# A change to a kernel

A Trainium2 kernel in raw Bass. Each change is traced through the code before it is run; then its result is given, and at the end why.

## The inputs

From the reference program:

~~~python
kernel_name = 'mk_metaformer_d1_conv_nchw512_582b3a'
~~~

The reference program's inputs, by name, type and shape:

~~~text
x: float32 [8, 512, 64, 64]
L0_conv_bias: float32 [512]
L0_conv_up_filter: float32 [12]
L0_conv_down_filter: float32 [12]
L0_ffn_gate_w: float32 [64, 512]
L0_ffn_gate_b: float32 [64]
L0_ffn_w1: float32 [64, 512, 256]
L0_ffn_w3: float32 [64, 512, 256]
L0_ffn_w2: float32 [64, 256, 512]
~~~

## The kernel

This version passes the check below. Parts that the changes do not touch are left out, as marked.

~~~python
import numpy as np
import concourse.bass as bass
import concourse.mybir as mybir
F32 = mybir.dt.float32
F16 = mybir.dt.float16
ALU = mybir.AluOpType
ACT = mybir.ActivationFunctionType
AX = mybir.AxisListType
P = 128
H = W = 64
UP = 138
MAIN = 128
REM = UP - MAIN
REMP = 16
VW = MAIN + REMP
TAPS = 12
TAIL = 5
CG = 8
JG = CG // 2
# ... lines 20 to 25 stand in the diff
def conv_phase(nc, x, bias, bias_cols, consts, out, scratch=()):
    from contextlib import ExitStack
    NI, C = x.shape[0], x.shape[1]
    G = C // CG
    NG = NI * G
    PAIRS = C // 2
    RING = 2 * PAIRS
# ... lines 33 to 38 stand in the diff
        def ps(name, shape):
            return ctx.enter_context(nc.psum_tensor(name, shape, F32))
        def sem(name):
            return ctx.enter_context(nc.semaphore(name))
        cw = {}
        shapes = {k: v.shape[1] for k, v in consts.items()}
        at = dict(zip(shapes, np.cumsum([0] + list(shapes.values())).tolist()))
        stage = sb("c_stage", [P, sum(shapes.values())])
        scaled = sb("c_scaled", [P, max(shapes.values())])
        for k, n in shapes.items():
            cw[k] = [sb(f"c_{k}_{q}", [P, n], F16) for q in ("hi", "lo")]
        up1 = [t[:, 0:2 * VW] for t in cw["up_rows"]]
# ... lines 51 to 56 left out
        corner_mask = cw["corner_mask"][0][:]
        ones_rows = cw["bias_ones"][0][:]
        pick_rows = cw["bias_pick"][0][:]
        bias_row = sb("bias_row", [P, C], F16)
        bias_col = sb("bias_col", [P, G], F16)
        b_row = sb("b_row", [P, C])
        b_col = sb("b_col", [P, G])
# ... lines 64 to 84 stand in the diff
        v_ps = ps("v_ps", [P, 2, 512])
        z_ps = ps("z_ps", [P, 3, 512])
        w_ps = ps("w_ps", [P, 512])
        r_ps = ps("r_ps", [P, 512])
# ... lines 89 to 138 stand in the diff
        block = ctx.enter_context(nc.Block())
        @block.sync
# ... lines 141 to 147 stand in the diff
                    sp.sem_inc(s_pass, 1)
                wait(sp, s_ld[s], (m - s) * 8)
# ... lines 150 to 164 stand in the diff
                    sp.dma_start(out_v[bass.ds(k * JG, JG)].rearrange("a p w -> p a w"),
                                 ob[:, u % 2]).then_inc(s_st[u % 2], 16)
            for m in range(AHEAD):
# ... lines 168 to 175 stand in the diff
                    for s in range(2):
                        load(i * 2 + s + AHEAD, s, False)
                        stores(i * 2 + s)
            if LOADS > 2 * LPI:
                with sp.Fori(fresh // 2, (LOADS - AHEAD) // 2) as i:
                    for s in range(2):
                        load(i * 2 + s + AHEAD, s, True)
                        stores(i * 2 + s)
            with sp.Fori(max(0, LOADS - AHEAD), LOADS) as c:
                stores(c)
# ... lines 186 to 245 stand in the diff
            for k, t in consts.items():
                act.dma_start(stage[:, at[k]:at[k] + shapes[k]], t).then_inc(s_const, 16)
            act.wait_ge(s_zero, 2)
# ... lines 249 to 314 stand in the diff
                dve.tensor_scalar(scaled[:, 0:n], stage[:, at[k]:at[k] + n], scale.get(k, 1.0), None, ALU.mult).then_inc(s_cv, 1)
                dve.wait_ge(s_cv, 3 * i + 1)
                dve.tensor_copy(cw[k][0][:], scaled[:, 0:n]).then_inc(s_cv, 1)
                dve.wait_ge(s_cv, 3 * i + 2)
                if k == "average":
                    dve.tensor_copy(average[:], scaled[:, 0:n]).then_inc(s_cv, 1)
                else:
                    dve.tensor_tensor(cw[k][1][:], scaled[:, 0:n], cw[k][0][:], ALU.subtract).then_inc(s_cv, 1)
                dve.wait_ge(s_cv, 3 * i + 3)
            n = 3 * len(shapes)
            dve.wait_ge(s_bias, 64)
            for src, dst in ((b_row, bias_row), (b_col, bias_col)):
                dve.tensor_scalar(src[:], src[:], -(2.0 ** 0.5), None, ALU.mult).then_inc(s_cv, 1)
                dve.wait_ge(s_cv, n + 1)
                dve.tensor_copy(dst[:], src[:]).then_inc(s_cv, 1)
# ... lines 330 to 355 stand in the diff
                dve.tensor_copy(st[:, 0:1, :], mom[:, 0:1, :]).then_inc(s_momr, 1)
                dve.tensor_tensor(mom[:, 0, :], mom[:, 0, :], mom[:, 0, :], ALU.mult).then_inc(s_momr, 1)
                dve.wait_ge(s_momr, 4 * n + 3)
                dve.tensor_tensor(mom[:, 1, :], mom[:, 1, :], mom[:, 0, :], ALU.subtract).then_inc(s_momr, 1)
                dve.wait_ge(s_momr, 4 * n + 4)
# ... lines 361 to 411 stand in the diff
            def mm(dst, a, b, first=False):
                return pe.matmul(dst, a, b, start=first, stop=False, skip_group_check=True)
            def split(dst, a, b, first=False):
                mm(dst, a[0], b[0], first)
# ... lines 416 to 431 stand in the diff
                              start=True, stop=False, skip_group_check=True)
                    for i in range(nmain):
                        ch = 3 * c + i
                        jp, jj, cp = ch // 4, ch // 2 % 2, ch % 2
                        m = split(z_ps[:, c, i * UP:(i + 1) * UP], [t[:, s, cp * MAIN:(cp + 1) * MAIN, jp] for t in VD],
                                  [t[:, jj, :] for t in up2])
                    if c == 2:
                        mm(z_ps[:, c, 2 * UP:3 * UP], pick_rows,
                           bias_col[:, bass.ds(g % G, 1)].broadcast_to([P, UP]))
                        for jj in range(2):
# ... lines 442 to 452 stand in the diff
                split(w_ps[:].rearrange("p (c h) -> p c h", c=CG)[:, :, H - TAIL:H],
                      [t[:, s, CG, 0:MAIN] for t in ZD], dn3r)
                split(r_ps[0:CG * REM, 0:H], [t[:, s].rearrange("p c r -> p (c r)") for t in ZT], dn3, True)
                split(r_ps[0:CG * REM, H - TAIL:H],
                      [t[:, s].rearrange("p c r -> p (c r)") for t in ZC], dn3c).then_inc(s_wmm, 1)
            def cols_down(g, s):
                pe.wait_ge(s_wl, 2 * g + 2)
                wait(pe, s_ob, g)
                for j in range(JG):
                    split(o_ps[:, j * W:(j + 1) * W], [t[:, s, 2 * j * H:(2 * j + 2) * H] for t in WD], dn4, j == 0)
                ov = o_ps[:, 0:JG * W].rearrange("p (j w) -> p j w", j=JG)
                for cp in range(2):
                    m = split(ov[64 * cp:64 * cp + 64, :, W - TAIL:W], [t[:, s, :] for t in RD],
# ... lines 466 to 481 stand in the diff
            pe.wait_ge(s_cv, 3 * len(shapes) + 6)
            over_groups(pe, lead, boundary)
def conv_layouts(up, down):
    u = np.zeros((UP, H), up.dtype)
    for t in range(TAPS):
        for h in range(H):
            u[2 * h + t, h] = up[t]
    d = np.zeros((H, UP), down.dtype)
# ... lines 490 to 494 left out
    a = np.zeros((2, H, 2 * VW), up.dtype)
    b = np.zeros((2, W, 2, UP), up.dtype)
    for q in range(2):
        a[q, :, q * MAIN:(q + 1) * MAIN] = ut[:, :MAIN]
        a[q, :, 2 * MAIN + q * REMP:2 * MAIN + q * REMP + REM] = ut[:, MAIN:]
# ... lines 500 to 502 left out
    c["down_main"] = dt[:MAIN].copy()
    c["down_main_neg"] = dt[:MAIN].copy()
    blk = np.zeros((2, 2, REMP, 2, CG, TAIL), down.dtype)
    cor = np.zeros((2, 2, REMP, 2, TAIL), down.dtype)
    mask = np.zeros((2, 2, REMP, 2, CG, REM), np.float32)
    pick = np.zeros((P, 2, 2, REMP, 2), np.float32)
    for jj in range(2):
        for jp in range(2):
            for cp in range(2):
                ch = 4 * jp + 2 * jj + cp
                blk[jj, cp, :REM, jp, ch] = dt[MAIN:, H - TAIL:]
                cor[jj, cp, :REM, jp] = dt[MAIN:, H - TAIL:]
                mask[jj, cp, :, jp, ch] = 1
                pick[ch, jj, cp, :, jp] = 1
                pick[32 + ch, jj, cp, :, jp] = 1
    c["down_tail_block"] = blk.reshape(P, -1)
    c["down_tail_corner"] = cor.reshape(P, -1)
    cols = np.zeros((P, 2, JG, TAIL), down.dtype)
    for ch in range(CG):
        cols[ch * REM:(ch + 1) * REM, ch % 2, ch // 2] = dt[MAIN:, H - TAIL:]
    c["down_tail_cols"] = cols.reshape(P, -1)
    c["corner_mask"] = mask.reshape(P, -1)
    c["bias_pick"] = pick.reshape(P, -1)
    ones = np.zeros((P, P), np.float32)
    ones[0] = ones[32] = 1
    c["bias_ones"] = ones
    return c
# ... lines 530 to 536 stand in the diff
GROUPS, PICK_GROUPS, TOPK = 8, 4, 8
ROUTE_SCALE = 2.5
WSCALE = 64.0
CAP = 1024
# ... lines 541 to 543 left out
class Steps:
    def __init__(self, eng, sem):
        self.eng, self.sem, self.j, self.base = eng, sem, 0, 0
# ... lines 547 to 552 left out
    def sync(self, settle=False):
        self.eng.wait_ge(self.sem, self.base + self.j)
        if settle:
            self.eng.sem_inc(self.passed, 1)
    def end(self):
        assert self.j == self.per, (self.j, self.per)
def over_pairs(eng, flags, images, per_image, pair):
# ... lines 560 to 566 left out
def route_phase(nc, out, gate_wt, gate_b, consts, xtok, xrows, slots, flags, executed):
    from contextlib import ExitStack
    U32, I32 = mybir.dt.uint32, mybir.dt.int32
    NI, C = out.shape[0], out.shape[1]
# ... lines 571 to 573 left out
    E = gate_wt.shape[1]
# ... lines 575 to 579 left out
    with ExitStack() as ctx:
        def sb(name, shape, dt=F32):
            return ctx.enter_context(nc.sbuf_tensor("r_" + name, shape, dt))
        def ps(name, shape):
            return ctx.enter_context(nc.psum_tensor("r_" + name, shape, F32))
        def sem(name):
            return ctx.enter_context(nc.semaphore("r_" + name))
        xs = sb("xs", [P, 2, KC, TOK])
        xt = sb("xt", [P, 2, TB, C])
        xn = sb("xn", [P, TB, C])
# ... lines 590 to 604 left out
        pos, over, slot = (sb(n, [P, TB, E]) for n in ("pos", "over", "slot"))
# ... lines 606 to 622 left out
        s_xt, s_sd, s_xh, s_sg = sem("xt_copied"), sem("std"), sem("x_hi"), sem("scores")
        s_flag, s_pass = sem("flag_set"), sem("pass")
# ... lines 625 to 643 left out
        def batches(eng, body):
            eng.wait_ge(s_prep, 7)
            for b in range(2):
                body(b, b)
                wait(eng, s_flag, b)
            def pair(i):
                for s in range(2):
                    b = i * 2 + s
                    go = eng.value_load(flags[0:1, bass.ds(b, 1)], min_val=0, max_val=1)
                    with eng.If(go):
                        body(b, s)
                        eng.wait_ge(s_flag, b)
                        eng.sem_inc(s_pass, 1)
            over_pairs(eng, flags, NI, BPI, pair)
        @block.vector
        def _(dve):
# ... lines 660 to 669 left out
            dve.tensor_scalar(limit[:], first_slot, float(CAP), None, ALU.add).then_inc(s_prep, 1)
# ... lines 671 to 675 left out
            def body(b, s):
# ... lines 677 to 691 left out
                wait(dve, s_xh, b)
                for i in range(TB):
                    at["xn"] = d.did(dve.tensor_scalar(xn[:, i], xt[:, s, i], mv[:, i, 0:1], rstd[:, i:i + 1],
                                                       ALU.subtract, ALU.mult))
# ... lines 696 to 700 left out
                dve.wait_ge(s_xh, b + 1)
# ... lines 702 to 762 left out
                dve.tensor_scalar(executed[:], executed[:], 1.0, None, ALU.add).then_inc(s_ii, 1)
                wait(dve, s_flag, b)
                dve.sem_inc(s_pass, 1)
# ... lines 766 to 779 left out
                if not isinstance(b, int):
                    before = dve.value_load(issued[0:1, s:s + 1], min_val=16, max_val=NB * 16 * TB * TOPK)
                    dve.wait_ge(s_sc[s], before)
                    dve.sem_inc(s_pass, 1)
                    dve.wait_ge(s_ranks, b - 1)
                    dve.sem_inc(s_pass, 1)
# ... lines 786 to 797 left out
        def _(sp):
            sp.dma_start(gw[:], gate_wt.rearrange("(k p) e -> p k e", p=P)).then_inc(s_in, 16)
            sp.dma_start(gb[:], gate_b.rearrange("(a e) -> a e", a=1).broadcast_to([P, E])).then_inc(s_in, 16)
# ... lines 801 to 808 left out
            def body(b, s):
                wait(sp, s_t, b)
                if not isinstance(b, int):
                    sp.sem_inc(s_pass, 1)
# ... lines 813 to 821 left out
        def _(pool):
            pool.wait_ge(s_init, 16)
            def body(b, s):
                pool.wait_ge(s_dd, b * DSTEPS + at["done"])
                pool.sem_inc(s_pass, 1)
# ... lines 827 to 833 left out
                pool.sem_inc(s_ranks, 1)
            batches(pool, body)
        @block.scalar
        def _(act):
            def body(b, s):
                act.wait_ge(s_t, b + 1)
                wait(act, s_stx[s], (b - s) * 8)
                act.activation(xt[:, s], t_ps[:], ACT.Copy).then_inc(s_xt, 1)
                act.wait_ge(s_dd, b * DSTEPS + at["ve"])
                act.activation(sd[:], ve[:], ACT.Sqrt).then_inc(s_sd, 1)
                act.wait_ge(s_dd, b * DSTEPS + at["xn"])
                wait(act, s_str[s], (b - s) * 8)
                act.activation(hi_part(s), xn[:], ACT.Copy).then_inc(s_xh, 1)
# ... lines 847 to 889 left out
        def _(sp):
# ... lines 891 to 895 left out
            sp.sem_inc(s_pass, 1)
        @block2.gpsimd
        def _(pool):
            for s in range(2):
                n = pool.value_load(issued[0:1, s:s + 1], min_val=16, max_val=NB * 16 * TB * TOPK)
                pool.wait_ge(s_sc[s], n)
                pool.sem_inc(s_pass, 1)
def route_consts(T, E):
    p = np.arange(P)
    before = (p[:, None] < p[None, :]).astype(np.float32)
# ... lines 906 to 908 left out
        before, np.ones((P, P), np.float32), np.eye(P, dtype=np.float32),
        np.broadcast_to(np.arange(E) * CAP + 1.0, (P, E)).astype(np.float32),
        (p[:, None] + P * np.arange(TB)[None, :]).astype(np.float32),
        empty.astype(np.float32)], axis=1)
def expert_phase(nc, w1, w3, w2, ident, slots, xrows, xtok):
    from contextlib import ExitStack
    U32 = mybir.dt.uint32
    E, C, M = w1.shape
    KC, MC = C // P, M // P
# ... lines 918 to 923 left out
    with ExitStack() as ctx:
        def sb(name, shape, dt=F32):
            return ctx.enter_context(nc.sbuf_tensor("e_" + name, shape, dt))
        def ps(name, shape):
            return ctx.enter_context(nc.psum_tensor("e_" + name, shape, F32))
        def sem(name):
            return ctx.enter_context(nc.semaphore("e_" + name))
# ... lines 931 to 937 left out
        xt = [sb(f"xt_{q}", [P, 2, KC, CAP], F16) for q in ("hi", "lo")]
        wf = [sb(f"{n}_f", [P, KC, M]) for n in ("w1", "w3")] + [sb("w2_f", [P, MC, C])]
        wh = [[sb(f"{n}_{q}", [P, 2, C * M // P], F16) for q in ("hi", "lo")] for n in ("w1", "w3", "w2")]
        silu = sb("silu", [P, 2, HALF])
        hf = sb("h", [P, 2, HALF])
        h16 = [sb(f"h_{q}", [P, 2, MC, CAP], F16) for q in ("hi", "lo")]
# ... lines 944 to 954 left out
        s_ymm, s_ye, s_yo, s_pass = sem("y_mm"), sem("y_even"), sem("y_odd"), sem("pass")
# ... lines 956 to 967 left out
        def _(sp):
# ... lines 969 to 978 left out
            def step(e, s):
# ... lines 980 to 983 left out
        def _(pool):
            def gather(e, s):
# ... lines 986 to 993 left out
                pool.sem_inc(s_pass, 1)
# ... lines 995 to 1001 left out
            def step(e, s):
# ... lines 1003 to 1009 left out
                for t in range(NT):
                    pool.wait_ge((s_ye, s_yo)[t % 2], e * (NT // 2) + t // 2 + 1)
                    pool.sem_inc(s_pass, 1)
                    pool.indirect_dma_start(xtok, bass.IndirectOffsetOnAxis(ap=scatter_ids[:, s, t:t + 1], axis=0),
                                            yb[:, s, t], None, compute_op=ALU.add).then_inc(s_sc[s], 16)
# ... lines 1015 to 1018 left out
        def _(act):
            def w_hi(e, s, j):
# ... lines 1021 to 1026 left out
                act.activation(wh[j][0][:, s], wf[j][:].rearrange("p k m -> p (k m)"), ACT.Copy,
                               scale=WSCALE).then_inc(s_whi, 1)
            def x_hi(e, s, n):
# ... lines 1030 to 1032 left out
                act.activation(xt[0][:, s, n % KC, n // KC * HALF:(n // KC + 1) * HALF], x_ps[:, 0],
                               ACT.Copy).then_inc(s_xhi, 1)
            def step(e, s):
                o = 1 - s
                for u in range(UNITS):
                    act.wait_ge(s_hmm, e * (2 * UNITS) + 2 * u + 1)
                    wait(act, s_hf, e * UNITS + u - 1)
                    act.activation(silu[:, u % 2], h_ps[:, u % 2, 0], ACT.Silu, scale=1 / WSCALE).then_inc(s_silu, 1)
# ... lines 1041 to 1045 left out
                    act.activation(h16[0][:, s, u % MC, u // MC * HALF:(u // MC + 1) * HALF], hf[:, u % 2],
                                   ACT.Copy).then_inc(s_hhi, 1)
# ... lines 1048 to 1051 left out
                for t in range(0, NT, 2):
                    act.wait_ge(s_ymm, e * NT + t + 1)
                    act.activation(yb[:, s, t], y_ps[:, 0], ACT.Copy, scale=wcol[:, s, t:t + 1]).then_inc(s_ye, 1)
# ... lines 1055 to 1060 left out
        def _(dve):
            def w_lo(e, s, j):
                dve.wait_ge(s_whi, 3 * e + j + 1)
                dve.scalar_tensor_tensor(out=wh[j][1][:, s], in0=wf[j][:].rearrange("p k m -> p (k m)"),
                                         scalar=WSCALE, in1=wh[j][0][:, s], op0=ALU.mult,
                                         op1=ALU.subtract).then_inc(s_wlo, 1)
# ... lines 1067 to 1071 left out
            def weight_col(e, s):
# ... lines 1073 to 1076 left out
                dve.tensor_copy(wcol[:, s].unsqueeze(2), rows[:, s, :, bass.ds(e + C, 1)]).then_inc(s_wc, 1)
            def step(e, s):
# ... lines 1079 to 1081 left out
                for u in range(UNITS):
# ... lines 1083 to 1087 left out
                    dve.scalar_tensor_tensor(out=hf[:, u % 2], in0=h_ps[:, u % 2, 1], scalar=1 / WSCALE,
                                             in1=silu[:, u % 2], op0=ALU.mult, op1=ALU.mult).then_inc(s_hf, 1)
# ... lines 1090 to 1093 left out
                    dve.tensor_tensor(h16[1][:, s, u % MC, half], hf[:, u % 2], h16[0][:, s, u % MC, half],
                                      ALU.subtract).then_inc(s_hlo, 1)
# ... lines 1096 to 1099 left out
                for t in range(1, NT, 2):
                    dve.wait_ge(s_ymm, e * NT + t + 1)
                    dve.tensor_scalar(yb[:, s, t], y_ps[:, 1], wcol[:, s, t:t + 1], None, ALU.mult).then_inc(s_yo, 1)
# ... lines 1103 to 1111 left out
        def _(pe):
# ... lines 1113 to 1123 left out
            def products(e, s, u, j):
                wait(pe, s_hf, e * UNITS + u - 1)
                half = slice(u // MC * HALF, (u // MC + 1) * HALF)
                for k in range(KC):
                    for a, b in ((0, 0), (0, 1), (1, 0)):
                        col = k * M + u % MC * P
# ... lines 1130 to 1132 left out
            def step(e, s):
# ... lines 1134 to 1159 left out
def finish_phase(nc, ident, xtok, flags, executed, out):
    from contextlib import ExitStack
    C = out.shape[1]
# ... lines 1163 to 1167 left out
    with ExitStack() as ctx:
        def sem(name):
            return ctx.enter_context(nc.semaphore("f_" + name))
# ... lines 1171 to 1177 left out
        s_st, s_pass = [sem("stored0"), sem("stored1")], sem("pass")
# ... lines 1179 to 1193 left out
        def _(sp):
            sp.dma_start(ident_f[:], ident).then_inc(s_in, 16)
            def body(i, b, s):
                wait(sp, s_t[s], i)
                sp.sem_inc(s_pass, 1)
# ... lines 1199 to 1202 left out
        def _(pool):
            def body(i, b, s):
                pool.wait_ge(s_hi[s], i + 1)
                pool.wait_ge(s_lo[s], i + 1)
                pool.dma_start(pixels(b), chan[:, s]).then_inc(s_st[s], 16)
# ... lines 1208 to 1221 left out
        def _(act):
            def body(i, b, s):
                act.wait_ge(s_t[s], i + 1)
                wait(act, s_st[s], i * 16)
                act.activation(chan[:, s, 0:KC // 2], t_ps[:, s, 0:KC // 2], ACT.Copy).then_inc(s_hi[s], 1)
            batches(act, body)
        @block.vector
        def _(dve):
            def body(i, b, s):
                dve.wait_ge(s_t[s], i + 1)
                wait(dve, s_st[s], i * 16)
# ... lines 1233 to 1237 left out
        def _(sp):
            n = sp.value_load(executed[:], min_val=2, max_val=NB)
            for s in range(2):
                sp.wait_ge(s_st[s], ((n + 1 - s) // 2) * 16)
            sp.sem_inc(s_pass, 1)
def metaformer(nc, x, bias, bias_cols, gate_wt, gate_b, w1, w3, w2, moe_consts, *rest):
    out = rest[-1]
    consts = dict(zip(CONV_CONSTS, rest[:-1]))
    NI, C = x.shape[0], x.shape[1]
    E = w1.shape[0]
# ... lines 1248 to 1261 left out
def kernel(x, L0_conv_bias, L0_conv_up_filter, L0_conv_down_filter, L0_ffn_gate_w, L0_ffn_gate_b,
# ... lines 1263 to 1266 left out
    C = x.shape[1]
    T = x.shape[0] * x.shape[2] * x.shape[3]
    E = L0_ffn_gate_w.shape[0]
# ... lines 1270 to 1283 left out
~~~

## The check

Each version is built for the chip and then run in the instruction-level simulator with its race detector on. The run must end, and the outputs must be finite and agree with the reference within bounds. A version can fail by a data race, a semaphore race, a deadlock, NaN or inf, wrong values, a read of memory that it has not written, or a refusal by the build. The simulator fills memory that was never written with NaN and refuses most reads of bytes that still belong to an earlier tile. The race detector takes semaphore waits and drains, with what follows from them, as order. Queue order serves between TensorE's matmuls and transposes, except in the row-tile case below; on another engine it does not order a compute instruction's write after an earlier compute instruction's read, whatever the distance. It also counts as data races, when nothing orders them, two engines on one PSUM bank and 32-partition quadrant, reads included; two matmuls from different row tiles of one tiling mode into one bank and quadrant; and two Pool instructions in which different Q7 cores both read or both write the same 16 partitions, the cores being counted from each operand's start partition. A wait on an engine's compute instruction covers its earlier compute instructions. Most reads of SBUF or PSUM bytes last written under another tensor's name are refused, padding included.

## Change 1, to the kernel above

~~~diff
--- before.py
+++ after.py
@@ -20,6 +20,8 @@
 LN_EPS = 1e-6
 CLAMP = 256.0
 FILL = 2
+SPAN = 32
+PART = SPAN * JG // 2
 def wait(eng, sem, value):
     if not (isinstance(value, int) and value <= 0):
         eng.wait_ge(sem, value)
@@ -33,6 +35,7 @@
     x_v = x.rearrange("n (j q) h w -> (n j) (q h) w", q=2)
     out_v = out.rearrange("n (j q) h w -> (n j) (q h) w", q=2)
     CH = 4
+    NCH = G // SPAN
     with ExitStack() as ctx:
         def sb(name, shape, dt=F32):
             return ctx.enter_context(nc.sbuf_tensor(name, shape, dt))
@@ -64,21 +67,24 @@
         average = sb("average", [P, P])
         zeros = sb("zeros", [P, FILL * 576])
         ring = sb("x_ring", [P, RING, W])
-        acc_x = sb("acc_x", [P, JG, W])
-        acc_sq = sb("acc_sq", [P, JG, W])
+        parts = sb("parts", [P, NCH, W, 6])
+        means2 = sb("means2", [P, NCH, W, 2])
         sums = sb("sums", [P, 2, W])
         mom = sb("moments", [P, 2, W])
         std = sb("std", [P, W])
         stats = sb("stats", [P, 2, 2, W])
-        sq = sb("sq", [P, 2, JG, W])
-        xn = sb("xn", [P, 2, JG, W])
-        XD = [sb(f"x16_{q}", [P, 2, JG, W], F16) for q in ("hi", "lo")]
+        xc = sb("x_less_mean", [P, 2 * JG, W])
+        xn = sb("xn", [P, 2, 2 * JG, W])
+        XD = [sb(f"x16_{q}", [P, 2, 2 * JG, W], F16) for q in ("hi", "lo")]
         VD = [sb(f"v16_{q}", [P, 2, 2 * VW, 2], F16) for q in ("hi", "lo")]
         zr = sb("z_relu", [P, 3, 3 * UP])
         zk = sb("z_leaky", [P, 2, 9 * UP])
-        ZD = [sb(f"z16_{q}", [P, 2, 9, UP], F16) for q in ("hi", "lo")]
-        ZT = [sb(f"zt16_{q}", [P, 2, CG, REM], F16) for q in ("hi", "lo")]
-        ZC = [sb(f"zc16_{q}", [P, 2, CG, REM], F16) for q in ("hi", "lo")]
+        Z16 = sb("z16", [P, 2, 2, 9, UP], F16)
+        ZD = [Z16[:, :, q] for q in range(2)]
+        ZT16 = sb("zt16", [P, 2, 2, CG, REM], F16)
+        ZT = [ZT16[:, :, q] for q in range(2)]
+        ZC16 = sb("zc16", [P, 2, 2, CG, REM], F16)
+        ZC = [ZC16[:, :, q] for q in range(2)]
         WD = [sb(f"w16_{q}", [P, 2, CG * H], F16) for q in ("hi", "lo")]
         RD = [sb(f"r16_{q}", [CG * REM, 2, H], F16) for q in ("hi", "lo")]
         ob = sb("out_sb", [P, 2, JG, W])
@@ -89,50 +95,46 @@
         o_ps = ps("o_ps", [P, 512])
         s_const, s_cv, s_bias = sem("const_loaded"), sem("const_split"), sem("bias_split")
         s_zero, s_ld = sem("zeroed"), [sem("x_loaded_even"), sem("x_loaded_odd")]
-        s_sq, s_asq, s_ax, s_ax2, s_az = (sem("squared"), sem("sq_added"), sem("x_added"),
-                                           sem("x_added_by_pool"), sem("acc_zeroed"))
-        s_sum, s_mom, s_momr, s_var, s_std, s_stat = (sem("sums_ready"), sem("moments_mm"), sem("moments_read"),
-                                                      sem("var_ready"), sem("std_ready"), sem("stats_ready"))
+        s_part, s_sum = sem("parts_ready"), sem("sums_ready")
+        s_mom, s_momr, s_var, s_std, s_stat = (sem("moments_mm"), sem("moments_read"), sem("var_ready"),
+                                               sem("std_ready"), sem("stats_ready"))
         s_xc, s_xn, s_xh, s_xl = sem("x_centered"), sem("x_normed"), sem("x_hi"), sem("x_lo")
         s_vmm, s_vh, s_vl = sem("v_mm"), sem("v_hi"), sem("v_lo")
-        s_zmm, s_zr, s_zk, s_zh, s_zl, s_zc = (sem("z_mm"), sem("z_relu_done"), sem("z_leaky_done"),
-                                               sem("z_hi"), sem("z_lo"), sem("z_corner"))
-        s_zt, s_clip = [sem("z_rest_cols_hi"), sem("z_rest_cols_lo")], sem("z_clipped")
+        s_zmm, s_zr, s_zk = sem("z_mm"), sem("z_relu_done"), sem("z_leaky_done")
+        s_zh, s_zl, s_zc = sem("z_hi"), sem("z_lo"), sem("z_corner")
+        s_clip = sem("z_clipped")
         s_wmm, s_wh, s_wl = sem("w_mm"), sem("w_hi"), sem("w_lo")
         s_omm, s_ob, s_pass = sem("o_mm"), sem("out_ready"), sem("pass")
         s_st, s_fill = [sem("stored_even"), sem("stored_odd")], sem("scratch_zeroed")
-        FIRST = 10
-        LAG = 6
+        FIRST = 12
+        LAG = 10
         def over_groups(eng, lead, boundary):
             boundary(0)
             for k in range(FIRST):
-                lead(k, k % 2, NI > 1)
-            with eng.Fori(FIRST // 2, G // 2) as i:
-                lead(i * 2, 0, NI > 1)
-                lead(i * 2 + 1, 1, NI > 1)
+                lead(k, k % 4, NI > 1)
+            with eng.Fori(FIRST // 4, G // 4) as i:
+                for u in range(4):
+                    lead(i * 4 + u, u, NI > 1)
             if NI > 2:
                 with eng.Fori(1, NI - 1) as n:
                     boundary(n)
-                    with eng.Fori(0, G // 2) as i:
-                        lead(n * G + i * 2, 0, True)
-                        lead(n * G + i * 2 + 1, 1, True)
+                    with eng.Fori(0, G // 4) as i:
+                        for u in range(4):
+                            lead(n * G + i * 4 + u, u, True)
             if NI > 1:
                 boundary(NI - 1)
-                with eng.Fori((NI - 1) * G // 2, NG // 2) as i:
-                    lead(i * 2, 0, False)
-                    lead(i * 2 + 1, 1, False)
+                with eng.Fori((NI - 1) * G // 4, NG // 4) as i:
+                    for u in range(4):
+                        lead(i * 4 + u, u, False)
             for k in range(NG, NG + LAG):
-                lead(k, k % 2, False)
+                lead(k, k % 4, False)
         def live(k):
             return not isinstance(k, int) or 0 <= k < NG
         def gated(k, lag):
             g = k - lag
             return g, live(g)
-        JP = JG // 2
-        def slot(k):
-            return bass.ds((k % (2 * G)) * JG, JG)
-        def slot_part(k, a, b):
-            return bass.ds((k % (2 * G)) * JG + a, b - a)
+        def slot(k, n=1):
+            return bass.ds((k % (2 * G)) * JG, n * JG)
         def x_loaded(eng, q):
             eng.wait_ge(s_ld[0], (q + 2 * CH) // (2 * CH) * 16)
             wait(eng, s_ld[1], (q + CH) // (2 * CH) * 16)
@@ -141,7 +143,7 @@
         def _(sp):
             LPI = G // CH
             LOADS = NI * LPI
-            AHEAD = LPI + 4
+            AHEAD = LPI + 10
             def load(m, s, reused):
                 if reused:
                     sp.wait_ge(s_ob, m * CH - 2 * G + CH)
@@ -150,15 +152,13 @@
                 a = m * (CH * JG)
                 sp.dma_start(ring[:, bass.ds(a % RING, CH * JG), :],
                              x_v[bass.ds(a, CH * JG)].rearrange("a p w -> p a w")).then_inc(s_ld[s], 16)
-            def zero_rows(c):
+            def zero_rows():
                 for t in scratch:
                     n = t.shape[1]
-                    sp.dma_start(t[bass.ds(c * (P * FILL), P * FILL), :].rearrange("(p a) c -> p (a c)", p=P),
-                                 zeros[:, 0:FILL * n]).then_inc(s_fill, 16)
-            pieces = [t.shape[0] // (P * FILL) for t in scratch]
-            assert all(n >= LOADS for n in pieces)
+                    for c in range(CAP // (P * FILL)):
+                        sp.dma_start(t[bass.ds(t.shape[0] - CAP + c * (P * FILL), P * FILL), :]
+                                     .rearrange("(p a) c -> p (a c)", p=P), zeros[:, 0:FILL * n]).then_inc(s_fill, 16)
             def stores(c):
-                zero_rows(c)
                 for u in range(CH):
                     k = c * CH + u
                     sp.wait_ge(s_ob, k + 1)
@@ -168,8 +168,7 @@
                 if m < LOADS:
                     load(m, m % 2, False)
             sp.wait_ge(s_zero, 3)
-            for c in range(LOADS, max(pieces, default=0)):
-                zero_rows(c)
+            zero_rows()
             fresh = max(0, min(LOADS, 2 * LPI) - AHEAD)
             if fresh:
                 with sp.Fori(0, fresh // 2) as i:
@@ -186,60 +185,27 @@
             for s in range(2):
                 sp.wait_ge(s_st[s], 16 * (NG // 2))
             if scratch:
-                sp.wait_ge(s_fill, 16 * sum(pieces))
+                sp.wait_ge(s_fill, 16 * len(scratch) * (CAP // (P * FILL)))
         @block.gpsimd
         def _(pool):
             pool.memset(b_row[:], 0.0).then_inc(s_zero, 1)
             pool.memset(b_col[:], 0.0).then_inc(s_zero, 1)
             pool.memset(zeros[:], 0.0).then_inc(s_zero, 1)
-            def add_x(q):
-                x_loaded(pool, q)
-                wait(pool, s_ax2, q)
-                pool.tensor_tensor(acc_x[:, JP:JG], acc_x[:, JP:JG], ring[:, slot_part(q, JP, JG), :],
-                                   ALU.add).then_inc(s_ax2, 1)
             def boundary(n):
-                pool.wait_ge(s_az, 2 * n + 4)
-                pool.wait_ge(s_stat, n + 1)
-                pool.sem_inc(s_pass, 1)
-                state["n"] = n
-            def lead(k, s, stats_too):
-                g, on = gated(k, 0)
-                if on:
-                    wait(pool, s_xl, g - 1)
-                    if not isinstance(g, int):
-                        pool.sem_inc(s_pass, 1)
-                    st = stats[:, bass.ds(state["n"] % 2, 1)]
-                    pool.tensor_tensor(xn[:, s], ring[:, slot(g), :],
-                                       st[:, :, 0:1, :].rearrange("p a b w -> p (a b) w").broadcast_to([P, JG, W]),
-                                       ALU.subtract).then_inc(s_xc, 1)
-                    pool.wait_ge(s_xc, g + 1)
-                    if not isinstance(g, int):
-                        pool.sem_inc(s_pass, 1)
-                    pool.tensor_tensor(xn[:, s], xn[:, s],
-                                       st[:, :, 1:2, :].rearrange("p a b w -> p (a b) w").broadcast_to([P, JG, W]),
-                                       ALU.mult).then_inc(s_xn, 1)
-                g, on = gated(k, 0)
-                if on and stats_too:
-                    add_x(g + G)
-                g, on = gated(k, 4)
+                pass
+            def lead(k, u, stats_too):
+                g, on = gated(k, 8)
+                s = u % 2
                 if on:
                     pool.wait_ge(s_zh, g + 1)
                     wait(pool, s_wmm, g - 1)
                     pool.tensor_tensor(ZD[1][:, s].rearrange("p a b -> p (a b)"), zk[:, s],
                                        ZD[0][:, s].rearrange("p a b -> p (a b)"), ALU.subtract).then_inc(s_zl, 1)
-                    for q in range(2):
-                        if q:
-                            pool.wait_ge(s_zl, g + 1)
-                        src = ZD[q][:, s, 8:9, MAIN:UP]
-                        pool.tensor_tensor(ZC[q][:, s], src.broadcast_to([P, CG, REM]),
-                                           corner_mask.rearrange("p (c r) -> p c r", r=REM),
-                                           ALU.mult).then_inc(s_zc, 1)
-            state = {}
-            pool.wait_ge(s_az, 2)
-            for q in range(CH):
-                add_x(q)
-            with pool.Fori(CH, G) as q:
-                add_x(q)
+                    pool.wait_ge(s_zl, g + 1)
+                    pool.tensor_tensor(ZC16[:, s], Z16[:, s, :, CG:CG + 1, MAIN:UP].broadcast_to([P, 2, CG, REM]),
+                                       corner_mask.rearrange("p (a c r) -> p a c r", a=1, r=REM)
+                                       .broadcast_to([P, 2, CG, REM]), ALU.mult).then_inc(s_zc, 1)
+                    pool.tensor_copy(ZT16[:, s], Z16[:, s, :, 0:CG, MAIN:UP]).then_inc(s_zc, 1)
             over_groups(pool, lead, boundary)
         @block.scalar
         def _(act):
@@ -249,66 +215,43 @@
             for r in (0, 32):
                 act.dma_start(b_row[r:r + 1, :], bias.rearrange("(a c) -> a c", a=1)).then_inc(s_bias, 16)
                 act.dma_start(b_col[r:r + CG, :], bias_cols).then_inc(s_bias, 16)
-            def square(q, s):
-                x_loaded(act, q)
-                wait(act, s_asq, q - 1)
-                act.activation(sq[:, s], ring[:, slot(q), :], ACT.Square).then_inc(s_sq, 1)
             def boundary(n):
                 act.wait_ge(s_var, n + 1)
                 act.activation(std[:], mom[:, 1, :], ACT.Sqrt).then_inc(s_std, 1)
-            def lead(k, s, stats_too):
-                o = 1 - s
-                g, on = gated(k, 4)
+            def lead(k, u, stats_too):
+                s, o = u % 2, 1 - u % 2
+                g, on = gated(k, 7)
                 if on:
-                    for c in range(3):
-                        act.wait_ge(s_zmm, 3 * g + c + 1)
-                        wait(act, s_zk, 3 * (g - 1) + c + 1)
-                        act.activation(zr[:, c], z_ps[:, c, 0:3 * UP], ACT.Relu, scale=0.2).then_inc(s_zr, 1)
+                    act.wait_ge(s_zmm, g + 1)
+                    wait(act, s_zk, g)
+                    act.activation(zr[:], z_ps[:, :, 0:3 * UP], ACT.Relu, scale=0.2).then_inc(s_zr, 1)
                 g, on = gated(k, 5)
                 if on:
-                    act.wait_ge(s_zl, g + 1)
-                    wait(act, s_wmm, g - 1)
-                    act.activation(ZT[1][:, o], ZD[1][:, o, 0:CG, MAIN:UP], ACT.Copy).then_inc(s_zt[1], 1)
-                g, on = gated(k, 3)
-                if on:
                     act.wait_ge(s_vmm, g + 1)
-                    wait(act, s_zmm, 3 * (g - 1))
+                    wait(act, s_zmm, g - 1)
                     act.activation(VD[0][:, o].rearrange("p i a -> p a i"), v_ps[:, :, 0:2 * VW],
                                    ACT.Copy).then_inc(s_vh, 1)
-                g, on = gated(k, 1)
-                if on:
-                    act.wait_ge(s_xn, g + 1)
-                    wait(act, s_vmm, g - 1)
-                    act.activation(XD[0][:, o], xn[:, o], ACT.Copy).then_inc(s_xh, 1)
-                g, on = gated(k, 0)
-                if on and stats_too:
-                    square(g + G, s)
-                g, on = gated(k, 4)
-                if on:
-                    act.wait_ge(s_clip, g + 1)
-                    wait(act, s_wmm, g - 1)
-                    wait(act, s_zc, 2 * (g - 1))
-                    act.activation(ZD[0][:, s].rearrange("p a b -> p (a b)"), zk[:, s], ACT.Copy).then_inc(s_zh, 1)
-                g, on = gated(k, 5)
+                if s == 0:
+                    g, on = gated(k, 2)
+                    if on:
+                        act.wait_ge(s_xn, g // 2 + 1)
+                        wait(act, s_vmm, g - 2)
+                        act.activation(XD[0][:, 1 - u // 2], xn[:, 1 - u // 2], ACT.Copy).then_inc(s_xh, 1)
+                g, on = gated(k, 9)
                 if on:
                     act.wait_ge(s_wmm, g + 1)
                     wait(act, s_omm, g - 1)
                     act.activation(WD[0][:, o], w_ps[:], ACT.Copy).then_inc(s_wh, 1)
                     act.activation(RD[0][:, o], r_ps[0:CG * REM, 0:H], ACT.Copy).then_inc(s_wh, 1)
-                g, on = gated(k, 4)
+                g, on = gated(k, 7)
                 if on:
-                    act.wait_ge(s_zh, g + 1)
-                    act.activation(ZT[0][:, s], ZD[0][:, s, 0:CG, MAIN:UP], ACT.Copy).then_inc(s_zt[0], 1)
-            for q in range(CH):
-                square(q, q % 2)
-            with act.Fori(CH // 2, G // 2) as i:
-                for s in range(2):
-                    square(i * 2 + s, s)
+                    act.wait_ge(s_clip, g + 1)
+                    wait(act, s_wmm, g - 1)
+                    wait(act, s_zc, 2 * (g - 1))
+                    act.activation(ZD[0][:, o].rearrange("p a b -> p (a b)"), zk[:, o], ACT.Copy).then_inc(s_zh, 1)
             over_groups(act, lead, boundary)
         @block.vector
         def _(dve):
-            dve.memset(acc_x[:], 0.0).then_inc(s_az, 1)
-            dve.memset(acc_sq[:], 0.0).then_inc(s_az, 1)
             scale = {"up_rows": 2.0, "up_cols": -2.0 * 2.0 ** 0.5, "down_main_neg": -1.0, "down_tail_cols": -1.0}
             dve.wait_ge(s_const, 16 * len(shapes))
             for i, (k, n) in enumerate(shapes.items()):
@@ -330,26 +273,32 @@
                 dve.wait_ge(s_cv, n + 2)
                 dve.tensor_tensor(dst[32:64, :], src[32:64, :], dst[32:64, :], ALU.subtract).then_inc(s_cv, 1)
                 n += 3
-            def add_sq(q, s):
-                dve.wait_ge(s_sq, q + 1)
-                wait(dve, s_asq, q)
-                dve.tensor_tensor(acc_sq[:], acc_sq[:], sq[:, s], ALU.add).then_inc(s_asq, 1)
-                x_loaded(dve, q)
-                wait(dve, s_ax, q)
-                dve.tensor_tensor(acc_x[:, 0:JP], acc_x[:, 0:JP], ring[:, slot_part(q, 0, JP), :],
-                                  ALU.add).then_inc(s_ax, 1)
+            def part(n, k, u):
+                if u == 0:
+                    x_loaded(dve, n * G + k // SPAN * SPAN + (SPAN - 1))
+                for w in range(2):
+                    col = k % SPAN * 2 + w
+                    dve.bn_stats(parts[:, bass.ds(k // SPAN, 1), bass.ds(col, 1), :].rearrange("p a w f -> p (a w f)"),
+                                 ring[:, bass.ds((n % 2) * PAIRS + (k // SPAN) * (SPAN * JG), SPAN * JG), bass.ds(col, 1)]
+                                 .rearrange("p j w -> p (j w)")).then_inc(s_part, 1)
             def boundary(n):
-                dve.wait_ge(s_ax, n * G + G)
-                dve.wait_ge(s_ax2, n * G + G)
-                dve.wait_ge(s_asq, n * G + G)
-                dve.tensor_reduce(sums[:, 0, :], acc_x[:].rearrange("p j w -> p w j"), AX.X, ALU.add).then_inc(s_sum, 1)
-                dve.tensor_reduce(sums[:, 1, :], acc_sq[:].rearrange("p j w -> p w j"), AX.X, ALU.add).then_inc(s_sum, 1)
-                dve.wait_ge(s_sum, 2 * n + 2)
-                dve.memset(acc_x[:], 0.0).then_inc(s_az, 1)
-                dve.memset(acc_sq[:], 0.0).then_inc(s_az, 1)
+                dve.wait_ge(s_part, (n + 1) * (NCH * W))
+                dve.sem_inc(s_pass, 1)
+                fields = parts[:].rearrange("p a w (o f) -> p a w o f", f=3)
+                mean, spread = fields[:, :, :, :, 1:2], fields[:, :, :, :, 2:3]
+                dve.tensor_reduce(sums[:, 0, :], mean.rearrange("p a w o f -> p w a (o f)"), AX.XY, ALU.add).then_inc(s_sum, 1)
+                dve.tensor_tensor(means2[:], mean.rearrange("p a w o f -> p a w (o f)"),
+                                  mean.rearrange("p a w o f -> p a w (o f)"), ALU.mult).then_inc(s_sum, 1)
+                dve.wait_ge(s_sum, 4 * n + 2)
+                dve.scalar_tensor_tensor(out=means2[:], in0=spread.rearrange("p a w o f -> p a w (o f)"), scalar=1.0 / PART,
+                                         in1=means2[:], op0=ALU.mult, op1=ALU.add).then_inc(s_sum, 1)
+                dve.wait_ge(s_sum, 4 * n + 3)
+                dve.tensor_reduce(sums[:, 1, :], means2[:].rearrange("p a w o -> p w a o"), AX.XY, ALU.add).then_inc(s_sum, 1)
+                state["n"] = n
                 dve.wait_ge(s_mom, n + 1)
                 if not isinstance(n, int) or n:
-                    dve.wait_ge(s_xn, n * G)
+                    dve.wait_ge(s_xn, n * (G // 2))
+                    dve.sem_inc(s_pass, 1)
                 st = stats[:, bass.ds(n % 2, 1)].rearrange("p a b w -> p (a b) w")
                 dve.tensor_copy(mom[:], r_ps[:, 2 * W:4 * W].rearrange("p (a w) -> p a w", a=2)).then_inc(s_momr, 1)
                 dve.wait_ge(s_momr, 4 * n + 1)
@@ -361,51 +310,66 @@
                 dve.tensor_scalar(mom[:, 1, :], mom[:, 1, :], 0.0, LN_EPS, ALU.max, ALU.add).then_inc(s_var, 1)
                 dve.wait_ge(s_std, n + 1)
                 dve.reciprocal(st[:, 1:2, :], std[:].unsqueeze(1)).then_inc(s_stat, 1)
-            def lead(k, s, stats_too):
-                o = 1 - s
-                g, on = gated(k, 4)
+            def lead(k, u, stats_too):
+                s, o = u % 2, 1 - u % 2
+                g, on = gated(k, 0)
+                if on and stats_too:
+                    part(state["n"] + 1, g % G, u)
+                st = stats[:, bass.ds(state["n"] % 2, 1)]
+                if s == 0:
+                    g, on = gated(k, 0)
+                    if on:
+                        wait(dve, s_xn, g // 2)
+                        dve.tensor_tensor(xc[:], ring[:, slot(g, 2), :],
+                                          st[:, :, 0:1, :].rearrange("p a b w -> p (a b) w").broadcast_to([P, 2 * JG, W]),
+                                          ALU.subtract).then_inc(s_xc, 1)
+                else:
+                    g, on = gated(k, 3)
+                    if on:
+                        dve.wait_ge(s_xh, g // 2 + 1)
+                        dve.tensor_tensor(XD[1][:, 1 - u // 2], xn[:, 1 - u // 2], XD[0][:, 1 - u // 2],
+                                          ALU.subtract).then_inc(s_xl, 1)
+                g, on = gated(k, 7)
                 if on:
+                    dve.wait_ge(s_zr, g + 1)
                     wait(dve, s_zl, g - 1)
-                    for c in range(3):
-                        dve.wait_ge(s_zr, 3 * g + c + 1)
-                        dve.scalar_tensor_tensor(out=zk[:, s, c * 3 * UP:(c + 1) * 3 * UP], in0=z_ps[:, c, 0:3 * UP],
-                                                 scalar=-CLAMP, in1=zr[:, c], op0=ALU.max,
-                                                 op1=ALU.min).then_inc(s_zk, 1)
-                    dve.wait_ge(s_zk, 3 * g + 3)
-                    dve.tensor_scalar(zk[:, s], zk[:, s], CLAMP, None, ALU.min).then_inc(s_clip, 1)
-                g, on = gated(k, 3)
+                    dve.scalar_tensor_tensor(out=zk[:, o].rearrange("p (a b) -> p a b", a=3), in0=z_ps[:, :, 0:3 * UP],
+                                             scalar=-CLAMP, in1=zr[:], op0=ALU.max, op1=ALU.min).then_inc(s_zk, 1)
+                g, on = gated(k, 7)
+                if on:
+                    dve.wait_ge(s_zk, g + 1)
+                    dve.tensor_scalar(zk[:, o], zk[:, o], CLAMP, None, ALU.min).then_inc(s_clip, 1)
+                g, on = gated(k, 5)
                 if on:
                     dve.wait_ge(s_vh, g + 1)
                     dve.tensor_tensor(VD[1][:, o].rearrange("p i a -> p a i"), v_ps[:, :, 0:2 * VW],
                                       VD[0][:, o].rearrange("p i a -> p a i"),
                                       ALU.subtract).then_inc(s_vl, 1)
-                g, on = gated(k, 1)
-                if on:
-                    dve.wait_ge(s_xh, g + 1)
-                    wait(dve, s_vmm, g - 1)
-                    dve.tensor_tensor(XD[1][:, o], xn[:, o], XD[0][:, o], ALU.subtract).then_inc(s_xl, 1)
-                g, on = gated(k, 0)
-                if on and stats_too:
-                    add_sq(g + G, s)
-                g, on = gated(k, 6)
-                if on:
-                    dve.wait_ge(s_omm, g + 1)
-                    wait(dve, s_st[s], 8 * (g - s))
-                    dve.tensor_tensor(ob[:, s], o_ps[:, 0:JG * W].rearrange("p (j w) -> p j w", j=JG),
-                                      ring[:, slot(g), :], ALU.add).then_inc(s_ob, 1)
-                g, on = gated(k, 5)
+                g, on = gated(k, 9)
                 if on:
                     dve.wait_ge(s_wh, 2 * g + 1)
                     dve.tensor_tensor(WD[1][:, o], w_ps[:], WD[0][:, o], ALU.subtract).then_inc(s_wl, 1)
                     dve.wait_ge(s_wh, 2 * g + 2)
                     dve.tensor_tensor(RD[1][:, o], r_ps[0:CG * REM, 0:H], RD[0][:, o],
                                       ALU.subtract).then_inc(s_wl, 1)
-            dve.wait_ge(s_az, 2)
-            for q in range(CH):
-                add_sq(q, q % 2)
-            with dve.Fori(CH // 2, G // 2) as i:
-                for s in range(2):
-                    add_sq(i * 2 + s, s)
+                g, on = gated(k, 10)
+                if on:
+                    dve.wait_ge(s_omm, g + 1)
+                    wait(dve, s_st[s], 8 * (g - s))
+                    dve.tensor_tensor(ob[:, s], o_ps[:, 0:JG * W].rearrange("p (j w) -> p j w", j=JG),
+                                      ring[:, slot(g), :], ALU.add).then_inc(s_ob, 1)
+                if s == 1:
+                    g, on = gated(k, 1)
+                    if on:
+                        dve.wait_ge(s_xc, g // 2 + 1)
+                        wait(dve, s_xh, (g - 2) // 2)
+                        dve.tensor_tensor(xn[:, u // 2], xc[:],
+                                          st[:, :, 1:2, :].rearrange("p a b w -> p (a b) w").broadcast_to([P, 2 * JG, W]),
+                                          ALU.mult).then_inc(s_xn, 1)
+            state = {"n": -1}
+            with dve.Fori(0, G // 4) as i:
+                for u in range(4):
+                    part(0, i * 4 + u, u)
             over_groups(dve, lead, boundary)
         @block.tensor
         def _(pe):
@@ -416,16 +380,17 @@
                 mm(dst, a[0], b[1])
                 return mm(dst, a[1], b[0])
             def rows_up(g, s):
-                pe.wait_ge(s_xl, g + 1)
+                pe.wait_ge(s_xl, g // 2 + 1)
                 wait(pe, s_vl, g)
                 for jp in range(2):
+                    j = s % 2 * JG + 2 * jp
                     m = split(v_ps[:, jp, 0:2 * VW],
-                              [t[:, s, 2 * jp:2 * jp + 2, :].rearrange("p j w -> p (j w)") for t in XD], up1, True)
+                              [t[:, s // 2, j:j + 2, :].rearrange("p j w -> p (j w)") for t in XD], up1, True)
                 m.then_inc(s_vmm, 1)
             def cols_up(g, s):
                 pe.wait_ge(s_vl, g + 1)
+                wait(pe, s_zr, g)
                 for c in range(3):
-                    wait(pe, s_zk, 3 * (g - 1) + c + 1)
                     nmain = min(3, CG - 3 * c)
                     pe.matmul(z_ps[:, c, 0:nmain * UP], ones_rows,
                               bias_row[:, bass.ds((g % G) * CG + 3 * c, nmain)].unsqueeze(2).broadcast_to([P, nmain, UP]),
@@ -442,11 +407,9 @@
                             m = split(z_ps[64 * jj:64 * jj + 64, c, 2 * UP:3 * UP],
                                       [t[:, s, 2 * MAIN:2 * VW, :].rearrange("p i a -> p (i a)") for t in VD],
                                       [t[:, jj, :] for t in up2])
-                    m.then_inc(s_zmm, 1)
+                m.then_inc(s_zmm, 1)
             def rows_down(g, s):
                 pe.wait_ge(s_zc, 2 * g + 2)
-                for q in range(2):
-                    pe.wait_ge(s_zt[q], g + 1)
                 wait(pe, s_wl, 2 * g)
                 for ch in range(CG):
                     split(w_ps[:, ch * H:(ch + 1) * H], [t[:, s, ch, 0:MAIN] for t in ZD], dn3, ch == 0)
@@ -466,16 +429,16 @@
                               [t[0:CG * REM, cp, :] for t in dn4r])
                 m.then_inc(s_omm, 1)
             def boundary(n):
-                pe.wait_ge(s_sum, 2 * n + 2)
+                pe.wait_ge(s_sum, 4 * n + 4)
                 if not isinstance(n, int) or n:
-                    pe.wait_ge(s_wl, 2 * (n * G - 5))
+                    pe.wait_ge(s_wl, 2 * (n * G - 9))
                 pe.matmul(r_ps[:, 2 * W:4 * W], average[:], sums[:].rearrange("p a w -> p (a w)"),
                           start=True, stop=True, skip_group_check=True).then_inc(s_mom, 1)
                 pe.wait_ge(s_var, n + 1)
                 pe.sem_inc(s_pass, 1)
-            def lead(k, s, stats_too):
-                o = 1 - s
-                for lag, step, par in ((5, rows_down, o), (6, cols_down, s), (3, cols_up, o), (2, rows_up, s)):
+            def lead(k, u, stats_too):
+                o, s = 1 - u % 2, u % 2
+                for lag, step, par in ((9, rows_down, o), (10, cols_down, s), (4, rows_up, u), (6, cols_up, s)):
                     g, on = gated(k, lag)
                     if on:
                         step(g, par)
@@ -530,7 +493,7 @@
 def average_matrix(C):
     a = np.zeros((2, H, 2, H), np.float32)
     for h in range(H):
-        a[:, h, :, h] = 1.0 / C
+        a[:, h, :, h] = PART / C
     return a.reshape(P, P)
 TB = 4
 TOK = TB * P
~~~

### Trace

1. The diff, in order.
 - Constants: `SPAN = 32`, `PART = 64`, and `NCH = G // SPAN`.
 - Tensors: `acc_x`, `acc_sq`, `sq` go. `parts`, `means2`, `xc` arrive; `xn` and `XD` become pair sized; `Z16`, `ZT16`, `ZC16` fuse hi and lo.
 - Semaphores: `s_part` is new; `s_sq`, `s_asq`, `s_ax`, `s_ax2`, `s_az`, `s_zt` go.
 - `FIRST = 12`, `LAG = 10`, and loops of four leads.
 - Sync: `AHEAD = LPI + 10`; `zero_rows` clears only the last `CAP` rows.
 - Pool: lag 8 only, with `s_zl` and two `s_zc` increments.
 - ACT: one `zr` over three banks of `z_ps`; `XD[0]` by pair; the `ZT` copies leave.
 - DVE: `bn_stats`, `xc`, `xn`, a single `zk` over three banks, new order and lags.
 - PE: lags 9, 10, 4, 6; `cols_up` waits `s_zr` in place of `s_zk`, and `s_zmm` counts once a group.
 - `average_matrix` takes `PART / C`.

2. Space. The `576`-wide rows suggest C = 512, so G = 64 and `x_ring` takes 131072 bytes. New bytes: parts 3072, means2 1024, xc 2048, xn +2048, XD +2048. Removed: 4096. Growth is 6144. The printed conv tensors come to about 204750 bytes against about 208 KiB usable. Lines 51 to 56 are left out, so the total is not exact, but it shows no overflow.

3. Statistics. One image issues 64 groups × 2 `bn_stats` = 128 = `NCH * W`, matching `wait_ge(s_part, (n + 1) * (NCH * W))`. Each instruction takes 128 values; taking its six outputs as two (count, mean, count × variance) triples, each covers 64 values = `PART`. The mean times `PART / C` and `spread / PART + mean²` then give the first two moments. The Trainium skill does not give that output layout. `means2` in place is guarded by `s_sum` at 4n+2 and 4n+3, and PE waits 4n+4.

4. Does `xn` read the reciprocal's result too early, now that Pool's `s_stat` wait is gone? `dve.wait_ge(s_xc, g // 2 + 1)` sits directly before `xn`; `xc` was issued after the reciprocal, and that wait covers the earlier DVE instructions. The mean row is covered by `wait_ge(s_momr, 4 * n + 3)`.

5. Pair slots. At k=2, ACT takes g=0 into `XD[0][:, 1 - 2 // 2]`, slot 0. At k=3, DVE writes `XD[1]` slot 0. At k=4, PE reads slot u//2 = 0 with u=0. The overwrite is held by `wait(act, s_vmm, g - 2)`. The DVE's own read of `xn` for pair g/2−2, at lead g−1, precedes the write at lead g+1. That write follows `wait_ge(s_vh, g - 3)`, which implies `rows_up(g-4)` and so the needed `s_xl`. Ordered.

6. Do the loads keep up? AHEAD = 26 loads = 104 groups; `part` of image 1 first needs group 95. At k=32 it needs load 31, issued after `stores(4)`, so `s_ob` ≥ 20. By then the DVE has finished lead 31, whose lag 10 gives 22. A middle image adds 64n to both sides. No hang here.

7. Scratch rows. Skipping rows below `shape[0] - CAP` depends on route stores covering them; the lines that write the token rows are left out, so only this much is visible. The fill count `len(scratch) * 4` agrees with the loop.

8. Z chain. Zk is double buffered, guarded by `wait(dve, s_zl, g - 1)`; zr is single, guarded by `wait(act, s_zk, g)`. `Z16`, `ZC16` and `ZT16` follow `s_wmm`, directly or through `s_zh`. `rows_down` takes `s_zc` at 2g+2, which covers Pool's earlier `zl` as well. Closed.

9. `z_ps`, the replaced wait. The readers of group g−1 are ACT, `act.activation(zr[:], z_ps[...])`, and DVE, `scalar_tensor_tensor(... in0=z_ps[:, :, 0:3 * UP] ...).then_inc(s_zk, 1)`. `cols_up(g)` now has `pe.wait_ge(s_vl, g + 1)` and `wait(pe, s_zr, g)`. `s_zr` = g only shows ACT's read finished; the DVE read itself starts on the same count. What covers the DVE read?

10. A middle trip. At lead k, PE runs `rows_up(k-4)` before `cols_up(k-6)`. `rows_up` has `wait(pe, s_vl, k-4)`, which needs the VD low part of group k−5, issued in DVE lead k. In that lead the DVE issues zk of k−7 first, then the clip, then the VD part. So `s_vl` ≥ k−4 covers zk(k−7), exactly group g−1. At k=7, `rows_up(3)` waits `s_vl` ≥ 3, covering zk(0) before `cols_up(1)`. In the steady state the missing wait is replaced.

11. The last trips. `over_groups` ends with leads NG to NG+9. `rows_up(k-4)` is live only to k = NG+3. At k = NG+4 it is skipped, but `cols_up(NG-2)` still runs. Its waits are `s_vl` ≥ NG−1 and `s_zr` ≥ NG−2. The former was reached in DVE lead NG+3, whose zk was group NG−4. The read of group NG−3 comes in DVE lead NG+4 and is not covered.

12. Can another PE wait in lead NG+4 cover it? `rows_down(NG-5)` waits `s_zc` 2(NG−5)+2 and `s_wl` for NG−6. `cols_down(NG-6)` waits `s_wl` 2(NG−6)+2, produced in DVE lead NG+3, and `s_ob` NG−6, also no later than lead NG+3. None reaches zk(NG−3). No line inside `cols_up` waits further; its matmuls with `start=True` begin at once. At k = NG+5, `cols_up(NG-1)` waits `s_vl` ≥ NG, from lead NG+4, while zk(NG−2) is in lead NG+5: the same gap again.

13. Consequence. TensorE writes all three `z_ps` banks while VectorE may still be reading them. The Trainium skill's PSUM page says hardware does not arbitrate a TensorE write against a VectorE read of one bank and quadrant, and that it raises a collision. Both instructions become ready on the same `s_zr` increment, so overlap is also likely in time.

14. Remaining places. The boundary wait `s_wl` ≥ 2(nG−9) equals the groups finished through lead nG−1 at lag 9, so it neither hangs nor leaves `r_ps` unguarded. A tour of lead k (zr, vh, VD, rows_up, cols_up, clip, zh) finds no cycle.

15. Weighing. The steady state is ordered, and no certain build refusal or deadlock shows. The drain of the pipeline leaves two unordered write-after-read pairs on `z_ps`, present on every schedule. The forecast is a data race on PSUM between `cols_up` and the DVE's leaky step in the last leads.

Verdict before the run: it fails with a data race (chance of passing: 7 in 100).

### Result

The version failed with a data race.

~~~text
PsumBankConflict: PSUM bank conflict (core 0): DVE READ(z_ps) and the earlier PE WRITE(z_ps) both use PSUM bank 2, partitions 0-31, and nothing orders them: the earlier instruction is PE instruction #46320 and engine DVE is only synchronized with PE instructions through #46259.
Prior Instruction I-5410 :  PE Matmult out=[dt.float32@z_ps_set+276:[[1536, 128], [1, 138]]] in=[dt.float16@c_up_cols_hi_set+138:[[276, 128], [1, 138]], dt.float16@v16_lo_set:[[1152, 128], [2, 128]]] start_tensor_calc=False stop_tensor_calc=False tile_size=(128, 128) tile_position=(0, 0) 
Current Instruction I-2775 : DVE TensorScalarPtr wait:S[z_lo]>=508 out=[dt.float32@z_leaky_set+1242:[[2484, 128], [1, 1242]]] in=[dt.float32@z_ps_set:[[1536, 128], [512, 3], [1, 414]], -256, dt.float32@z_relu_set:[[1242, 128], [1, 1242]]] op0=AluOpType.max reverse0=False op1=AluOpType.min reverse1=False apply_transpose=False is_tensor_scalar_addr=False is_scalar_tensor_tensor=True is_tensor_tensor_scan=False negate_second_output=False  update:S[z_leaky_done]++1
~~~

## Trying a fix

Steps 11 and 12 found it. DVE waits z_lo ≥ 508, so its read is zk of group 509, NG−3 if NG is 512; PE's unordered I-5410 fits `cols_up(510)`. The wait can count `s_zk`, which orders both readers of `z_ps`, since that instruction follows ACT's `s_zr`.

~~~diff
--- before.py
+++ after.py
@@ -390,5 +390,5 @@
             def cols_up(g, s):
                 pe.wait_ge(s_vl, g + 1)
-                wait(pe, s_zr, g)
+                wait(pe, s_zk, g)
                 for c in range(3):
                     nmain = min(3, CG - 3 * c)
~~~

At count g, `s_zk` shows the DVE read of group g−1 finished, and the ACT read before it. The zk of k−7 in DVE lead k needs only `s_zmm` from PE lead k−1 and Pool's earlier `s_zl`, so no cycle arises. The count stays one a group and no space is added. What remains is a fault in the phases after the convolution, chiefly the scratch rows that are no longer zeroed, whose writers are left out. Chance of passing: 82 in 100.

The patched version passed the check.

The run confirms that counting `s_zk` orders the reported pair, for the simulator and its inputs; no chip ran it. The patch cures the fault. It gives up only the early start on ACT's count, which was the fault.

The forecast's "needs only `s_zmm`" and `s_zl` is too narrow: zk(k−7) also waits `s_zr`, and earlier lines of that DVE lead wait `s_ld`, `s_xn` or `s_xh`. The pass shows no cycle.

## Why change 1 failed

The rule is in the check: two engines on one PSUM bank and 32-partition quadrant have to be ordered, reads included. Before the change, `wait(pe, s_zk, 3 * (g - 1) + c + 1)` counted the last reader of each bank.

The Trainium skill's PSUM page says colliding readers mostly get wrong data, and a write that simply lands first would replace group g-1's values, so a chip is exposed as well (not run).

The trace in hindsight. The forecast was right. Steps 11 and 12 decided it, and the reported pair is the first of the two that they named. The second, zk(NG-2) against `cols_up(NG-1)`, is ordered in the patched version by the same `s_zk` wait.

Step 2 rested on C = 512 and on lines 51 to 56; the failing run settles that the build accepts the kernel and its space. Step 3 assumed the `bn_stats` layout. The patched version keeps the statistics code and passes, so that doubt closes in the simulator.

Step 7 rested on route stores that are left out. The patched version keeps the shorter `zero_rows` and passes, so on the inputs run the rows it skips caused no NaN, wrong value or refused read.

To carry over. When a wait on a buffer's last reader is weakened to an earlier reader in a software pipeline, find which other stage's wait still covers the last one, and retrace the drain trips where that stage is no longer issued.
